# A change to a kernel

A Trainium2 kernel in Tile for eight cores. Each change is traced through the code before it is run; then its result is given, and at the end why.

## The inputs

From the reference program:

~~~python
kernel_name = 'mk_prb_d1_jaxref_r4_2ace6d'
_drawn_inputs = setup_float32
def setup_float32(seed: int=0):
    np.random.seed(seed)
    _w = jnp.asarray
    def _L0_attn_setup():
        import jax, jax.numpy as jnp
        import numpy as np
        HEADS = 16
        DIM_HEAD = 64
        SEG = 128
        P = 16
        def rmsnorm(x, g, eps=1e-06):
            var = jnp.mean(x * x, axis=-1, keepdims=True)
            return x * jax.lax.rsqrt(var + eps) * g
        key = jax.random.key(0)
        ks = jax.random.split(key, 6)
        B, S, D = (2, 1024, 256)
        inner = HEADS * DIM_HEAD
        return {'x': jax.random.normal(ks[0], (B, S, D), jnp.float32), 'gamma': jnp.ones((D,), jnp.float32), 'w_qkv': jax.random.normal(ks[1], (D, inner * 3), jnp.float32) * D ** (-0.5), 'w_out': jax.random.normal(ks[2], (inner, D), jnp.float32) * inner ** (-0.5), 'pm_k': jax.random.normal(ks[3], (HEADS, P, DIM_HEAD), jnp.float32) * 0.02, 'pm_v': jax.random.normal(ks[4], (HEADS, P, DIM_HEAD), jnp.float32) * 0.02}
    _L0_attn_in = _L0_attn_setup()
    def _L0_ffn_setup():
        import jax, jax.numpy as jnp
        import numpy as np
        B, T, D = (2, 256, 256)
        H, DK, K = (8, 128, 8)
        NKEYS = 64
        NEXP = NKEYS * NKEYS
        def _rmsnorm(x, w, eps=1e-06):
            inv = jax.lax.rsqrt(jnp.mean(x * x, axis=-1, keepdims=True) + eps)
            return x * inv * w
        key = jax.random.key(0)
        ks = jax.random.split(key, 5)
        return {'x': jax.random.normal(ks[0], (B, T, D), jnp.float32), 'w_q': jax.random.normal(ks[1], (H * 2 * DK, D), jnp.float32) * 0.02, 'keys': jax.random.normal(ks[2], (H, NKEYS, 2, DK), jnp.float32) * 0.02, 'expert_down': jax.random.normal(ks[3], (NEXP, D), jnp.float32) * 0.02, 'expert_up': jax.random.normal(ks[4], (NEXP, D), jnp.float32) * 0.02, 'norm_w': jnp.ones((D,), jnp.float32)}
    _L0_ffn_in = _L0_ffn_setup()
    _d = {'L0_attn_x': _L0_attn_in['x'], 'L0_attn_gamma': _L0_attn_in['gamma'], 'L0_attn_w_qkv': _L0_attn_in['w_qkv'], 'L0_attn_w_out': _L0_attn_in['w_out'], 'L0_attn_pm_k': _L0_attn_in['pm_k'], 'L0_attn_pm_v': _L0_attn_in['pm_v'], 'L0_ffn_w_q': _L0_ffn_in['w_q'], 'L0_ffn_keys': _L0_ffn_in['keys'], 'L0_ffn_expert_down': _L0_ffn_in['expert_down'], 'L0_ffn_expert_up': _L0_ffn_in['expert_up'], 'L0_ffn_norm_w': _L0_ffn_in['norm_w']}
    _x0 = _d['L0_attn_x']
    _d['L0_attn_x'] = jax.random.normal(jax.random.fold_in(jax.random.key(0), 1), (2, 2048, 256), dtype=_x0.dtype)
    del _x0
    return _d
def setup_float32(seed=0):
    import zlib
    import numpy as np
    out = dict(_drawn_inputs(seed))
    spreads = {'L0_attn_gamma': (1.0, 0.6), 'L0_ffn_norm_w': (1.0, 0.6)}
    factors = {'L0_attn_pm_k': 64.0,
     'L0_attn_pm_v': 200.0,
     'L0_ffn_w_q': 6.012,
     'L0_ffn_keys': 5.944,
     'L0_ffn_expert_down': 6.048,
     'L0_ffn_expert_up': 5.892,
     'L0_attn_w_qkv': 8.0,
     'L0_attn_w_out': 8.0}
    for name, (base, spread) in spreads.items():
        noise = np.random.default_rng([zlib.crc32(name.encode()), seed]).standard_normal(out[name].shape)
        drawn = base * np.exp(spread * noise) if base else spread * noise
        out[name] = jnp.asarray(drawn.astype(out[name].dtype))
    for name, factor in factors.items():
        out[name] = (out[name] * factor).astype(out[name].dtype)
    return out
def setup_inputs():
    return {k: jnp.asarray(v).astype(jnp.bfloat16) for k, v in setup_float32(0).items()}
~~~

## The kernel

This version passes the check below.

~~~python
import concourse.bass as bass
import concourse.tile as tile
from concourse import mybir
F32 = mybir.dt.float32
F16 = mybir.dt.float16
BF16 = mybir.dt.bfloat16
I32 = mybir.dt.int32
I16 = mybir.dt.int16
U16 = mybir.dt.uint16
ALU = mybir.AluOpType
ACT = mybir.ActivationFunctionType
AX = mybir.AxisListType
NEG = -1.0e30
TT = 4
def input_shard_spec():
    return {"L0_attn_x": ("core_a", ("core_b", "hbm"), None)}
def kernel(tc, ins, outs):
    nc = tc.nc
    x = ins["L0_attn_x"]
    out = outs[0]
    cp = tc.alloc_tile_pool(name="const", bufs=1)
    at = tc.alloc_tile_pool(name="at", bufs=1)
    lw = tc.alloc_tile_pool(name="lw", bufs=1)
    early = tc.alloc_tile_pool(name="early", bufs=1, side="right")
    pd = tc.alloc_tile_pool(name="pd", bufs=2, side="right", space=bass.MemoryType.PSUM)
    po = tc.alloc_tile_pool(name="po", bufs=2, space=bass.MemoryType.PSUM)
    ps = tc.alloc_tile_pool(name="ps", bufs=4, space=bass.MemoryType.PSUM)
    def mm_bank():
        return ps.tile([128, 512], F32, tag="mm", name="mm", bufs=4)
    def d_bank():
        return pd.tile([128, 512], F32, tag="d", name="d", bufs=2)
    def o_bank(shape, name, dt=F32):
        return po.tile(shape, dt, tag="o", name=name, bufs=2)
    E = mybir.EngineType
    manual = tc.manual_schedule(engines={E.PE, E.Activation, E.DVE, E.Pool, E.SP})
    manual.__enter__()
    x_sb = cp.tile([128, TT, 256], BF16, name="x_sb")
    nc.sync.dma_start(out=x_sb[:], in_=x[:, :, :].flatten_outer_dims().rearrange("(t p) d -> p t d", p=128))
    gam = cp.tile([128, 2], BF16, name="gam")
    nrm = cp.tile([128, 2], BF16, name="nrm")
    with nc.allow_non_contiguous_dma("tiny per-partition vectors"):
        nc.scalar.dma_start(out=gam[:], in_=ins["L0_attn_gamma"][:].rearrange("(c p) -> p c", p=128))
        nc.scalar.dma_start(out=nrm[:], in_=ins["L0_ffn_norm_w"][:].rearrange("(c p) -> p c", p=128))
    wqkv = lw.tile([128, 2, 3072], BF16, name="wqkv")
    wsrc = ins["L0_attn_w_qkv"][:, :].rearrange("(c p) n -> p c n", p=128)
    def load_w(a, b):
        nc.sync.dma_start(out=wqkv[:, :, a:b], in_=wsrc[:, :, a:b])
    keysT = early.tile([128, 8, 64, 2], BF16, name="keysT")
    nc.sync.dma_start_transpose(out=keysT[:].rearrange("p h k s -> p (h k s)"), in_=ins["L0_ffn_keys"][:, :, :, :].rearrange("h k s d -> (h k s) d"))
    wq_sb = early.tile([128, 16, 256], BF16, name="wq_sb")
    for n in range(2):
        nc.sync.dma_start(out=wq_sb[:, 8 * n : 8 * n + 8, :], in_=ins["L0_ffn_w_q"][n * 1024 : (n + 1) * 1024, :].rearrange("(g p) d -> p g d", p=128))
    pmk_sb = cp.tile([128, 2, 2, 64], BF16, name="pmk_sb")
    pmv_sb = cp.tile([128, 2, 64], BF16, name="pmv_sb")
    pk = ins["L0_attn_pm_k"][:, :, :].rearrange("(g h) p d -> (h p) g d", g=2)
    pv = ins["L0_attn_pm_v"][:, :, :].rearrange("(g h) p d -> (h p) g d", g=2)
    for dup in range(2):
        nc.scalar.dma_start(out=pmk_sb[:, :, dup, :], in_=pk)
    nc.scalar.dma_start(out=pmv_sb[:], in_=pv)
    load_w(0, 512)
    load_w(1024, 1536)
    downT = lw.tile([128, 2, 4096], BF16, name="downT")
    for n in range(2):
        for d in range(2):
            nc.sync.dma_start_transpose(out=downT[:, d, n * 2048 : (n + 1) * 2048], in_=ins["L0_ffn_expert_down"][n * 2048 : (n + 1) * 2048, d * 128 : (d + 1) * 128])
    load_w(2048, 3072)
    load_w(512, 1024)
    load_w(1536, 2048)
    wout = cp.tile([128, 8, 256], BF16, name="wout")
    nc.sync.dma_start(out=wout[:], in_=ins["L0_attn_w_out"][:, :].rearrange("(c p) d -> p c d", p=128))
    up_sb = cp.tile([128, 32, 256], BF16, name="up_sb")
    nc.sync.dma_start(out=up_sb[:], in_=ins["L0_ffn_expert_up"][:, :].rearrange("(c r) d -> r c d", r=128))
    def diag(dt, name):
        t = cp.tile([128, 128], dt, name=name)
        nc.gpsimd.memset(t[:], 0.0)
        nc.gpsimd.affine_select(out=t[:], in_=t[:], pattern=[[-1, 128]], compare_op=ALU.not_equal, fill=1.0, base=0, channel_multiplier=1)
        return t
    mhalf = cp.tile([128, TT], F32, name="mhalf")
    nc.gpsimd.memset(mhalf[:], -0.5)
    id32 = diag(F32, "id32")
    iota_k = early.tile([128, 8, 64], I32, name="iota_k")
    nc.gpsimd.iota(iota_k[:], pattern=[[0, 8], [1, 64]], base=0, channel_multiplier=0)
    idb = diag(BF16, "idb")
    pmkbd = cp.tile([128, 8, 2, 16], BF16, name="pmkbd")
    nc.gpsimd.memset(pmkbd[:], 0.0)
    maskr = cp.tile([128, 4, 128], BF16, name="maskr")
    nc.gpsimd.memset(maskr[:], 0.0)
    nc.gpsimd.affine_select(out=maskr[:], in_=maskr[:], pattern=[[0, 4], [-1, 128]], compare_op=ALU.is_ge, fill=NEG, base=0, channel_multiplier=1)
    st = cp.tile([128, TT, 6], F32, name="st")
    mv = cp.tile([128, TT, 2], F32, name="mv")
    for t in range(TT):
        nc.vector.bn_stats(out=st[:, t, :], in_=x_sb[:, t, :])
        nc.vector.bn_aggr(out=mv[:, t, :], in_=st[:, t, :])
    ve = cp.tile([128, TT], F32, name="ve")
    dd = cp.tile([128, TT], F32, name="dd")
    rstd = cp.tile([128, TT], F32, name="rstd")
    nc.vector.tensor_scalar(out=ve[:], in0=mv[:, :, 1], scalar1=1e-5, scalar2=1e-6, op0=ALU.add, op1=ALU.mult)
    nc.vector.tensor_tensor(out=dd[:], in0=ve[:], in1=mv[:, :, 1], op=ALU.add)
    nc.gpsimd.tensor_tensor(out=rstd[:], in0=dd[:], in1=mhalf[:], op=ALU.pow)
    g32 = cp.tile([128, 2, 2], F32, name="g32")
    nc.vector.tensor_copy(out=g32[:, 0, :], in_=gam[:])
    nc.vector.tensor_copy(out=g32[:, 1, :], in_=nrm[:])
    y = early.tile([128, TT, 256], F32, name="y")
    for t in range(TT):
        nc.vector.tensor_scalar(out=y[:, t, :], in0=x_sb[:, t, :], scalar1=mv[:, t, 0:1], scalar2=rstd[:, t : t + 1], op0=ALU.subtract, op1=ALU.mult)
    hT = cp.tile([128, 2, 512], F16, name="hT")
    xT = cp.tile([128, 2, 512], F16, name="xT")
    yp = [mm_bank(), mm_bank()]
    for c in range(2):
        for t in range(TT):
            nc.tensor.transpose(yp[c][:, t * 128 : (t + 1) * 128], y[:, t, c * 128 : (c + 1) * 128], id32[:])
    def to_xT(c):
        for g in range(2):
            nc.vector.tensor_scalar(out=xT[:, c, g * 256 : (g + 1) * 256].rearrange("p (h w q) -> p w h q", h=2, w=2), in0=yp[c][:, g * 256 : (g + 1) * 256].rearrange("p (w h q) -> p w h q", h=2, w=2),
                                    scalar1=g32[:, 1, c : c + 1], scalar2=None, op0=ALU.mult)
    def to_hT(c):
        nc.scalar.activation(out=hT[:, c, :], in_=yp[c][:], func=ACT.Copy, scale=g32[:, 0, c : c + 1])
    to_hT(0)
    to_xT(1)
    to_hT(1)
    to_xT(0)
    V = at.tile([128, TT, 16, 65], BF16, name="V")
    nc.gpsimd.memset(V[:, :, :, 64:65], 1.0)
    blk = cp.tile([128, 8], F32, name="blk")
    pmvbd = cp.tile([128, 2, 8, 65], BF16, name="pmvbd")
    iota16 = cp.tile([128, 16, 128], I16, name="iota16")
    def late_constants():
        nc.gpsimd.memset(blk[:], 1.0)
        nc.gpsimd.affine_select(out=blk[:], in_=blk[:], pattern=[[-16, 8]], compare_op=ALU.is_ge, fill=0.0, base=0, channel_multiplier=1)
        nc.gpsimd.affine_select(out=blk[:], in_=blk[:], pattern=[[16, 8]], compare_op=ALU.is_ge, fill=0.0, base=15, channel_multiplier=-1)
        nc.gpsimd.tensor_copy(out=pmvbd[:, 0, :, 64], in_=blk[:])
        nc.gpsimd.tensor_copy(out=pmvbd[:, 1, :, 64], in_=blk[:])
        for h in range(8):
            nc.gpsimd.tensor_scalar(out=pmvbd[:, :, h, 0:64], in0=pmv_sb[:], scalar1=blk[:, h : h + 1], scalar2=None, op0=ALU.mult)
        nc.gpsimd.iota(iota16[:], pattern=[[1, 16], [0, 128]], base=0, channel_multiplier=0)
    M = early.tile([128, 2, 1024], F16, name="M")
    def key_matrix():
        for n in range(2):
            for c in range(2):
                mp = mm_bank()
                for g in range(8):
                    hs = n * 8 + g
                    nc.tensor.matmul(mp[:, g * 64 : (g + 1) * 64], lhsT=wq_sb[:, hs, c * 128 : (c + 1) * 128], rhs=keysT[:, hs // 2, :, hs % 2], start=True, stop=True)
                if c:
                    nc.vector.tensor_copy(out=M[:, c, n * 512 : (n + 1) * 512], in_=mp[:])
                else:
                    nc.scalar.copy(out=M[:, c, n * 512 : (n + 1) * 512], in_=mp[:])
    fin = cp.tile([128, TT, 64], F32, name="fin")
    xnat = xT[:].rearrange("p c (g h w q) -> p c g w h q", g=2, w=2, h=2)
    r16 = cp.tile([128, 256], I16, name="r16")
    c16x = cp.tile([128, 2, 256], I16, name="c16x")
    fsb = cp.tile([128, 256], BF16, name="fsb")
    def topk(t):
        sk = early.tile([128, 16, 64], I32, name="sk", bufs=2)
        v = early.tile([128, 8, 2, 8], F32, name="v", bufs=2)
        sp = [d_bank(), d_bank()]
        for n in range(2):
            for c in range(2):
                nc.tensor.matmul(sp[n][:], lhsT=xT[:, c, t * 128 : (t + 1) * 128], rhs=M[:, c, n * 512 : (n + 1) * 512], start=c == 0, stop=c == 1)
        yield
        for n in range(2):
            nc.vector.scalar_tensor_tensor(
                out=sk[:, n * 8 : (n + 1) * 8, :].rearrange("p a b -> p (a b)"), in0=sp[n][:].bitcast(I32), scalar=-64,
                in1=iota_k[:].rearrange("p a b -> p (a b)"), op0=ALU.bitwise_and, op1=ALU.bitwise_or)
            for hs in range(n * 8, n * 8 + 8):
                nc.vector.max(out=v[:, hs // 2, hs % 2, :], in_=sk[:, hs, :].bitcast(F32))
            if n == 0:
                yield
        ii = early.tile([128, 8, 2, 8], I32, name="ii", bufs=2)
        nc.vector.tensor_single_scalar(out=ii[:].rearrange("p a b c -> p (a b c)"), in_=v[:].rearrange("p a b c -> p (a b c)").bitcast(I32), scalar=63, op=ALU.bitwise_and)
        i1 = early.tile([128, 8, 8], F32, name="i1", bufs=2)
        nc.gpsimd.tensor_scalar(out=i1[:], in0=ii[:, :, 0, :], scalar1=64.0, scalar2=8192.0, op0=ALU.mult, op1=ALU.add)
        i2 = early.tile([128, 8, 8], F32, name="i2", bufs=2)
        nc.gpsimd.tensor_copy(out=i2[:], in_=ii[:, :, 1, :])
        cand = early.tile([128, 8, 28], F32, name="cand", bufs=2)
        ee = early.tile([128, 8, 28], F32, name="ee", bufs=2)
        for (eng, o, a, b) in ((nc.vector, cand, v[:, :, 0, :], v[:, :, 1, :]), (nc.gpsimd, ee, i1[:], i2[:])):
            eng.tensor_tensor(out=o[:, :, 0:16].rearrange("p h (a b) -> p h a b", a=2), in0=a[:, :, 0:2].unsqueeze(3).to_broadcast([128, 8, 2, 8]),
                              in1=b.unsqueeze(2).to_broadcast([128, 8, 2, 8]), op=ALU.add)
            eng.tensor_tensor(out=o[:, :, 16:28].rearrange("p h (a b) -> p h a b", a=6), in0=a[:, :, 2:8].unsqueeze(3).to_broadcast([128, 8, 6, 2]),
                              in1=b[:, :, 0:2].unsqueeze(2).to_broadcast([128, 8, 6, 2]), op=ALU.add)
        key = early.tile([128, 8, 28, 2], U16, name="key", bufs=2)
        nc.gpsimd.tensor_scalar(out=key[:, :, :, 0].bitcast(BF16), in0=cand[:], scalar1=0.0, scalar2=None, op0=ALU.max)
        yield
        top = early.tile([128, 8, 8], F32, name="top", bufs=2)
        for h in range(8):
            nc.vector.max(out=top[:, h, :], in_=cand[:, h, :])
        yield
        ge = early.tile([128, 8, 28], F32, name="ge", bufs=2)
        nc.vector.tensor_tensor(out=ge[:], in0=cand[:], in1=top[:, :, 7:8].to_broadcast([128, 8, 28]), op=ALU.is_ge)
        nc.vector.tensor_tensor(out=key[:, :, :, 1], in0=ge[:], in1=ee[:], op=ALU.mult)
        for h in range(8):
            nc.vector.max(out=fin[:, t, h * 8 : (h + 1) * 8], in_=key[:, h, :, :].rearrange("p a b -> p (a b)").bitcast(F32))
        yield
        if t % 2 == 1:
            g = t // 2
            fp = o_bank([128, 128], "fp")
            nc.tensor.transpose(fp[:], fin[:, 2 * g : 2 * g + 2, :].rearrange("p t k -> p (t k)"), id32[:])
            pair = fp[:].bitcast(U16).rearrange("p (u two) -> p u two", two=2)
            sl = slice(g * 128, (g + 1) * 128)
            nc.vector.tensor_scalar(out=c16x[:, 0, sl].bitcast(U16), in0=pair[:, :, 1], scalar1=7, scalar2=31, op0=ALU.logical_shift_right, op1=ALU.bitwise_and)
            nc.vector.tensor_single_scalar(out=r16[:, sl].bitcast(U16), in_=pair[:, :, 1], scalar=127, op=ALU.bitwise_and)
            nc.vector.tensor_copy(out=fsb[:, sl], in_=pair[:, :, 0].bitcast(BF16))
            nc.gpsimd.tensor_single_scalar(out=c16x[:, 1, sl], in_=c16x[:, 0, sl], scalar=-16.0, op=ALU.add)
        yield
    G = cp.tile([128, 32, 512], BF16, name="G")
    B = [cp.tile([128, 32, 128], BF16, name=f"B{g}") for g in range(2)]
    y_sb = cp.tile([128, TT, 256], BF16, name="y_sb")
    A = [None, None]
    dview = downT[:].rearrange("p d (c r) -> p d c r", c=32)
    def activations(g):
        sl = slice(g * 256, (g + 1) * 256)
        for cp_ in range(16):
            dp = d_bank()
            for c2 in range(2):
                for d in range(2):
                    nc.tensor.matmul(dp[:, c2 * 256 : (c2 + 1) * 256], lhsT=dview[:, d, 2 * cp_ + c2, :], rhs=xnat[:, d, g], start=d == 0, stop=d == 1)
            nc.scalar.activation(out=G[:, 2 * cp_ : 2 * cp_ + 2, sl], in_=dp[:].rearrange("p (c t) -> p c t", c=2), func=ACT.Gelu)
            yield
    def onehots_b(g):
        sl = slice(g * 128, (g + 1) * 128)
        for i in range(2):
            csl = slice(16 * i, 16 * i + 16)
            nc.vector.tensor_tensor(out=B[g][:, csl, :], in0=c16x[:, i : i + 1, sl].to_broadcast([128, 16, 128]), in1=iota16[:], op=ALU.is_equal)
            yield
            for n in range(4):
                csl = slice(16 * i + 4 * n, 16 * i + 4 * n + 4)
                nc.gpsimd.tensor_tensor(out=B[g][:, csl, :], in0=B[g][:, csl, :], in1=fsb[:, sl].unsqueeze(1).to_broadcast([128, 4, 128]), op=ALU.mult)
                yield
    def onehots_a(g):
        sl = slice(g * 128, (g + 1) * 128)
        r16x = cp.tile([128, 8, 128], I16, name="r16x")
        for i in range(8):
            nc.gpsimd.tensor_single_scalar(out=r16x[:, i], in_=r16[:, sl], scalar=-16.0 * i, op=ALU.add)
        yield
        for i in range(8):
            nc.vector.tensor_tensor(out=A[g][:, 16 * i : 16 * i + 16, :], in0=r16x[:, i : i + 1].to_broadcast([128, 16, 128]), in1=iota16[:], op=ALU.is_equal)
            yield
    def select(g, pool, bank, ubs):
        for ub in ubs:
            w16 = pool.tile([128, 2, 32, 16], BF16, name="w16", bufs=2)
            for half in range(2):
                for u in range(half * 8, half * 8 + 8):
                    for h in range(2):
                        psl = slice(h * 64, h * 64 + 64)
                        nc.tensor.matmul(bank[:, h, u * 32 : (u + 1) * 32], lhsT=A[g][psl, :, ub * 16 + u], rhs=B[g][psl, :, ub * 16 + u], start=True, stop=True)
                us = slice(half * 8, half * 8 + 8)
                nc.scalar.copy(out=w16[:, :, :, us].rearrange("p h c u -> p h u c"), in_=bank[:, :, half * 256 : (half + 1) * 256].rearrange("p h (u c) -> p h u c", u=8))
            gh = G[:].rearrange("p c (w h q) -> p w h c q", w=TT, h=2)[:, g * 2 + ub // 4, :, :, (ub % 4) * 16 : (ub % 4) * 16 + 16]
            nc.vector.tensor_tensor(out=gh, in0=w16[:], in1=gh, op=ALU.mult)
            yield
    def chain(*gens):
        for x_ in gens:
            yield from x_
    def drain(gen, n=1000):
        for _ in range(n):
            if next(gen, "end") == "end":
                return
    OT = cp.tile([128, 8, 512], BF16, name="OT")
    def values(t):
        for n in range(2):
            vp = mm_bank()
            for c in range(2):
                nc.tensor.matmul(vp[:], lhsT=hT[:, c, t * 128 : (t + 1) * 128], rhs=wqkv[:, c, 2048 + n * 512 : 2048 + (n + 1) * 512], start=c == 0, stop=c == 1)
            nc.scalar.copy(out=V[:, t, n * 8 : (n + 1) * 8, 0:64], in_=vp[:].rearrange("p (h d) -> p h d", d=64))
    QK, S_, P_, PT_, PM = {}, {}, {}, {}, {}
    def qk(hp):
        QK[hp] = []
        for o, nm in ((0, "q"), (1024, "k")):
            pp = mm_bank()
            for c in range(2):
                nc.tensor.matmul(pp[:], lhsT=wqkv[:, c, o + hp * 128 : o + (hp + 1) * 128], rhs=hT[:, c, :], start=c == 0, stop=c == 1)
            t_ = at.tile([128, 512], F16, name=nm, bufs=4)
            nc.scalar.copy(out=t_[:], in_=pp[:])
            QK[hp].append(t_)
    def score(hp):
        g, j = hp // 4, hp % 4
        if j == 0:
            PM[g] = (at.tile([128, 4, 4, 2, 16], F32, name="pmS"), at.tile([128, 4, 4, 2], F32, name="mx", bufs=2), at.tile([128, 4, 4, 2], F32, name="nm", bufs=2))
        pmS, mx, nm_ = PM[g]
        q, k = QK[hp]
        sbs = [mm_bank(), mm_bank()]
        S_[hp] = sbs
        pmp = o_bank([128, 4, 2, 16], "pmp")
        for w in range(TT):
            nc.tensor.matmul(pmp[:, w].rearrange("p a b -> p (a b)"), lhsT=q[:, w * 128 : (w + 1) * 128], rhs=pmkbd[:, hp, :, :].rearrange("p a b -> p (a b)"), start=True, stop=True)
        for h2 in range(2):
            nc.tensor.matmul(sbs[h2][:], lhsT=idb[:], rhs=maskr[:].rearrange("p a b -> p (a b)"), start=True, stop=False)
        for w in range(TT):
            wsl = slice(w * 128, (w + 1) * 128)
            for h2 in range(2):
                psl = slice(h2 * 64, h2 * 64 + 64)
                nc.tensor.matmul(sbs[h2][:, wsl], lhsT=q[psl, wsl], rhs=k[psl, wsl], start=False, stop=w == TT - 1)
        nc.scalar.copy(out=pmS[:, j].rearrange("p a b c -> p (a b c)"), in_=pmp[:].rearrange("p a b c -> p (a b c)"))
        nc.vector.tensor_reduce(out=mx[:, j], in_=pmp[:], axis=AX.X, op=ALU.max)
        mm = at.tile([128, 4, 2], F32, name="mmx", bufs=2)
        for h2 in range(2):
            nc.vector.tensor_reduce(out=mm[:, :, h2], in_=sbs[h2][:].rearrange("p (w k) -> p w k", w=4), axis=AX.X, op=ALU.max)
        nc.vector.tensor_tensor(out=mx[:, j], in0=mx[:, j], in1=mm[:], op=ALU.max)
        nc.vector.tensor_single_scalar(out=nm_[:, j], in_=mx[:, j], scalar=-0.125, op=ALU.mult)
    def soft(hp):
        g, j = hp // 4, hp % 4
        P = at.tile([128, 4, 2, 128], BF16, name="P", bufs=2)
        for h2 in range(2):
            for w in range(TT):
                nc.scalar.activation(out=P[:, w, h2, :], in_=S_[hp][h2][:, w * 128 : (w + 1) * 128], func=ACT.Exp, bias=PM[g][2][:, j, w, h2 : h2 + 1], scale=0.125)
        PT_[hp] = at.tile([128, 4, 2, 128], BF16, tag=f"PT{j}", name=f"PT{j}")
        nc.sync.dma_start_transpose(out=PT_[hp][:].rearrange("p w h i -> p (w h) i"), in_=P[:].rearrange("p w h j -> p (w h j)"))
    def soft_pm(g):
        pmS, mx, _ = PM[g]
        nc.vector.tensor_tensor(out=pmS[:].rearrange("p a b c d -> p (a b c) d"), in0=pmS[:].rearrange("p a b c d -> p (a b c) d"),
                                in1=mx[:].rearrange("p a b c -> p (a b c)").unsqueeze(2).to_broadcast([128, 32, 16]), op=ALU.subtract)
        Pp = at.tile([128, 4, 4, 32], BF16, name="Pp")
        nc.scalar.activation(out=Pp[:].rearrange("p w j x -> p j w x"), in_=pmS[:].rearrange("p j w a b -> p j w (a b)"), func=ACT.Exp, scale=0.125)
        PT_[g, "pm"] = at.tile([128, 4, 128], BF16, name="PpT", bufs=2)
        nc.sync.dma_start_transpose(out=PT_[g, "pm"][:], in_=Pp[:].rearrange("p w j x -> p (w j x)"))
    def mix(g):
        PpT = PT_[g, "pm"]
        for jj in range(2):
            O = at.tile([128, 2, 4, 128], BF16, name="O", bufs=2)
            for j2 in range(2):
                j = jj * 2 + j2
                hp = g * 4 + j
                for wh in range(2):
                    ob = o_bank([128, 2, 2, 65], "ob")
                    for w2 in range(2):
                        w = wh * 2 + w2
                        nc.tensor.matmul(ob[:, w2, :, :].rearrange("p h e -> p (h e)"), lhsT=PpT[:, w, :],
                                         rhs=pmvbd[:, g, 2 * j : 2 * j + 2, :].rearrange("p h e -> p (h e)"), start=w2 == 0, stop=False)
                    for w2 in range(2):
                        w = wh * 2 + w2
                        for h2 in range(2):
                            nc.tensor.matmul(ob[:, w2, h2, :], lhsT=PT_[hp][:, w, h2, :], rhs=V[:, w, hp * 2 + h2, :], start=False, stop=w2 == 1 and h2 == 1)
                    rz = at.tile([128, 2, 2], F32, name="rz", bufs=2)
                    nc.vector.reciprocal(out=rz[:], in_=ob[:, :, :, 64])
                    nc.vector.tensor_tensor(out=O[:, j2, wh * 2 : wh * 2 + 2, :].rearrange("p w (h d) -> p w h d", h=2), in0=ob[:, :, :, 0:64],
                                            in1=rz[:].unsqueeze(3).to_broadcast([128, 2, 2, 64]), op=ALU.mult)
                    if wh == 1 and j2 == 1:
                        nc.sync.dma_start_transpose(out=OT[:, g * 4 + jj * 2 : g * 4 + jj * 2 + 2, :].rearrange("p j (w n) -> p (j w) n", w=4), in_=O[:].rearrange("p j w x -> p (j w x)"))
                    yield
    def step(gen, n=1):
        drain(gen, n)
    T = [topk(t) for t in range(TT)]
    key_matrix()
    qk(0)
    step(T[0])
    for g in range(2):
        kp2 = o_bank([128, 128], "kp2", BF16)
        nc.tensor.transpose(kp2[:], pmk_sb[:, g, :, :].rearrange("p a d -> p (a d)"), idb[:])
        kv = kp2[:].rearrange("p (j h q) -> p j h q", j=4, h=2)
        for h2 in range(2):
            psl = slice(h2 * 64, h2 * 64 + 64)
            nc.scalar.copy(out=pmkbd[psl, g * 4 : g * 4 + 4, h2, :], in_=kv[psl, :, h2, :])
    step(T[0])
    qk(1)
    score(0)
    step(T[0])
    late_constants()
    soft(0)
    step(T[1])
    step(T[0])
    qk(2)
    score(1)
    step(T[0])
    soft(1)
    step(T[1], 2)
    qk(3)
    score(2)
    step(T[2])
    step(T[1])
    soft(2)
    step(T[1])
    step(T[2])
    score(3)
    values(0)
    step(T[2])
    soft(3)
    values(1)
    step(T[1])
    B0 = onehots_b(0)
    step(B0)
    step(T[2])
    step(T[3])
    step(B0, 2)
    soft_pm(0)
    values(2)
    step(T[2])
    step(T[3])
    values(3)
    step(B0, 3)
    step(T[3])
    step(B0, 4)
    D = chain(activations(0), activations(1))
    m0 = mix(0)
    qk(4)
    step(D, 3)
    qk(5)
    step(D, 3)
    step(T[3])
    step(m0, 2)
    step(D, 3)
    qk(6)
    step(T[3])
    step(m0, 2)
    step(D, 3)
    score(4)
    qk(7)
    step(T[3], 2)
    early.release()
    a0 = tc.alloc_tile_pool(name="a0", bufs=1, side="right", reuse_waits="tile")
    A[0] = a0.tile([128, 128, 128], BF16, name="A0")
    A0 = onehots_a(0)
    step(A0)
    step(m0, 2)
    step(D, 3)
    step(A0, 2)
    step(m0, 2)
    step(D, 3)
    step(A0, 2)
    step(D, 6)
    score(5)
    step(A0, 4)
    drain(D)
    drain(A0)
    lw.release()
    a1 = tc.alloc_tile_pool(name="a1", bufs=1, reuse_waits="tile")
    A[1] = a1.tile([128, 128, 128], BF16, name="A1")
    pd.release()
    pw = tc.alloc_tile_pool(name="pw", bufs=1, side="right", space=bass.MemoryType.PSUM, reuse_waits="tile")
    wbank = pw.tile([128, 2, 512], F32, name="wbank")
    W0 = select(0, a1, wbank, range(8))
    B1 = onehots_b(1)
    A1 = onehots_a(1)
    m1 = mix(1)
    soft(4)
    soft(5)
    step(W0)
    score(6)
    drain(B1)
    step(W0)
    soft(6)
    score(7)
    step(W0)
    soft(7)
    step(A1, 2)
    step(W0)
    soft_pm(1)
    step(A1)
    step(W0)
    step(A1)
    step(m1, 2)
    step(W0)
    step(A1)
    step(m1, 2)
    step(W0)
    step(A1)
    step(m1, 2)
    step(W0)
    step(A1)
    step(m1, 2)
    drain(m1)
    ps.release()
    po.release()
    pf = tc.alloc_tile_pool(name="pf", bufs=1, space=bass.MemoryType.PSUM, reuse_waits="tile")
    acc = [pf.tile([128, 256], F32, tag=f"acc{t}", name=f"acc{t}") for t in range(TT)]
    def proj(t, first):
        for hp in range(8):
            nc.tensor.matmul(acc[t][:], lhsT=OT[:, hp, t * 128 : (t + 1) * 128], rhs=wout[:, hp, :], start=first and hp == 0, stop=not first and hp == 7)
    def combine(t, first):
        for c in range(32):
            nc.tensor.matmul(acc[t][:], lhsT=G[:, c, t * 128 : (t + 1) * 128], rhs=up_sb[:, c, :], start=first and c == 0, stop=not first and c == 31)
            if c == 15:
                yield
        yield
    def finish(t):
        nc.vector.tensor_tensor(out=y_sb[:, t, :], in0=acc[t][:], in1=x_sb[:, t, :], op=ALU.add)
    W1 = select(1, a1, wbank, range(8))
    C = [combine(t, t < 2) for t in range(TT)]
    step(C[0], 2)
    drain(A1)
    step(C[1])
    step(W1)
    proj(0, False)
    finish(0)
    step(W1)
    step(C[1])
    step(W1)
    proj(1, False)
    finish(1)
    step(W1)
    proj(2, True)
    step(W1)
    proj(3, True)
    step(W1)
    step(C[2])
    step(W1)
    step(C[2])
    step(W1)
    finish(2)
    drain(C[3])
    finish(3)
    manual.__exit__(None, None, None)
    a0.release()
    gx = tc.alloc_tile_pool(name="gx", bufs=1, side="right", reuse_waits="tile")
    every = gx.tile([128, 8, TT, 256], BF16, name="every")
    dst = out[:, :, :].flatten_outer_dims().rearrange("(r t p) d -> p r t d", r=8, t=TT)
    with tc.collective(replica_groups=[list(range(8))], shared_outs=[every[:]], sems=TT) as cc:
        for t in range(TT):
            cc.remote_dma_broadcast_einops(every[:, :, t, :], y_sb[:, t, :], remote_sem=cc.sems[t], repeat="R p d -> S p R d")
        for t in range(TT):
            cc.wait_inc(cc.sems[t], 16, acquire=[every[:, :, t, :]])
    for t in range(TT):
        nc.sync.dma_start(out=dst[:, :, t, :], in_=every[:, :, t, :])
    gx.release()
    a1.release()
    at.release()
    pf.release()
    pw.release()
    cp.release()
~~~

## The check

Each version is built for the chip and then run in the instruction-level simulator with its race detector on. The run must end, and the outputs must be finite and agree with the reference within bounds. A version can fail by a data race, a semaphore race, a deadlock, NaN or inf, wrong values, a read of memory that it has not written, or a refusal by the build. The simulator fills memory that was never written with NaN and refuses most reads of bytes that still belong to an earlier tile. Tile gives a tile its slot at its first write; tiles of one tag take their slots in the order in which the code first writes them, while other ready work may be reordered; a deadlock over slots is found when the kernel is built.

## Change 1, to the kernel above

~~~diff
--- before.py
+++ after.py
@@ -21,6 +21,7 @@
     cp = tc.alloc_tile_pool(name="const", bufs=1)
     at = tc.alloc_tile_pool(name="at", bufs=1)
     lw = tc.alloc_tile_pool(name="lw", bufs=1)
+    a0 = tc.alloc_tile_pool(name="a0", bufs=1, side="right")
     early = tc.alloc_tile_pool(name="early", bufs=1, side="right")
     pd = tc.alloc_tile_pool(name="pd", bufs=2, side="right", space=bass.MemoryType.PSUM)
     po = tc.alloc_tile_pool(name="po", bufs=2, space=bass.MemoryType.PSUM)
@@ -66,10 +67,6 @@
     load_w(2048, 3072)
     load_w(512, 1024)
     load_w(1536, 2048)
-    wout = cp.tile([128, 8, 256], BF16, name="wout")
-    nc.sync.dma_start(out=wout[:], in_=ins["L0_attn_w_out"][:, :].rearrange("(c p) d -> p c d", p=128))
-    up_sb = cp.tile([128, 32, 256], BF16, name="up_sb")
-    nc.sync.dma_start(out=up_sb[:], in_=ins["L0_ffn_expert_up"][:, :].rearrange("(c r) d -> r c d", r=128))
     def diag(dt, name):
         t = cp.tile([128, 128], dt, name=name)
         nc.gpsimd.memset(t[:], 0.0)
@@ -100,15 +97,15 @@
     g32 = cp.tile([128, 2, 2], F32, name="g32")
     nc.vector.tensor_copy(out=g32[:, 0, :], in_=gam[:])
     nc.vector.tensor_copy(out=g32[:, 1, :], in_=nrm[:])
-    y = early.tile([128, TT, 256], F32, name="y")
+    y = [at.tile([128, 2, 256], F32, tag="P", name=f"y{i}", bufs=2) for i in range(2)]
     for t in range(TT):
-        nc.vector.tensor_scalar(out=y[:, t, :], in0=x_sb[:, t, :], scalar1=mv[:, t, 0:1], scalar2=rstd[:, t : t + 1], op0=ALU.subtract, op1=ALU.mult)
+        nc.vector.tensor_scalar(out=y[t // 2][:, t % 2, :], in0=x_sb[:, t, :], scalar1=mv[:, t, 0:1], scalar2=rstd[:, t : t + 1], op0=ALU.subtract, op1=ALU.mult)
     hT = cp.tile([128, 2, 512], F16, name="hT")
     xT = cp.tile([128, 2, 512], F16, name="xT")
     yp = [mm_bank(), mm_bank()]
     for c in range(2):
         for t in range(TT):
-            nc.tensor.transpose(yp[c][:, t * 128 : (t + 1) * 128], y[:, t, c * 128 : (c + 1) * 128], id32[:])
+            nc.tensor.transpose(yp[c][:, t * 128 : (t + 1) * 128], y[t // 2][:, t % 2, c * 128 : (c + 1) * 128], id32[:])
     def to_xT(c):
         for g in range(2):
             nc.vector.tensor_scalar(out=xT[:, c, g * 256 : (g + 1) * 256].rearrange("p (h w q) -> p w h q", h=2, w=2), in0=yp[c][:, g * 256 : (g + 1) * 256].rearrange("p (w h q) -> p w h q", h=2, w=2),
@@ -204,9 +201,9 @@
             nc.gpsimd.tensor_single_scalar(out=c16x[:, 1, sl], in_=c16x[:, 0, sl], scalar=-16.0, op=ALU.add)
         yield
     G = cp.tile([128, 32, 512], BF16, name="G")
-    B = [cp.tile([128, 32, 128], BF16, name=f"B{g}") for g in range(2)]
     y_sb = cp.tile([128, TT, 256], BF16, name="y_sb")
-    A = [None, None]
+    A = [a0.tile([128, 128, 128], BF16, name="A0"), None]
+    B = [a0.tile([128, 32, 128], BF16, name="B0"), None]
     dview = downT[:].rearrange("p d (c r) -> p d c r", c=32)
     def activations(g):
         sl = slice(g * 256, (g + 1) * 256)
@@ -236,16 +233,17 @@
         for i in range(8):
             nc.vector.tensor_tensor(out=A[g][:, 16 * i : 16 * i + 16, :], in0=r16x[:, i : i + 1].to_broadcast([128, 16, 128]), in1=iota16[:], op=ALU.is_equal)
             yield
-    def select(g, pool, bank, ubs):
-        for ub in ubs:
-            w16 = pool.tile([128, 2, 32, 16], BF16, name="w16", bufs=2)
-            for half in range(2):
-                for u in range(half * 8, half * 8 + 8):
-                    for h in range(2):
-                        psl = slice(h * 64, h * 64 + 64)
-                        nc.tensor.matmul(bank[:, h, u * 32 : (u + 1) * 32], lhsT=A[g][psl, :, ub * 16 + u], rhs=B[g][psl, :, ub * 16 + u], start=True, stop=True)
-                us = slice(half * 8, half * 8 + 8)
-                nc.scalar.copy(out=w16[:, :, :, us].rearrange("p h c u -> p h u c"), in_=bank[:, :, half * 256 : (half + 1) * 256].rearrange("p h (u c) -> p h u c", u=8))
+    def select(g, banks):
+        for ub in range(8):
+            w16 = a0.tile([128, 2, 32, 16], BF16, name="w16", bufs=2)
+            wb = [banks(ub), banks(ub)]
+            for u in range(16):
+                for h in range(2):
+                    psl = slice(h * 64, h * 64 + 64)
+                    nc.tensor.matmul(wb[h][:, u * 32 : (u + 1) * 32], lhsT=A[g][psl, :, ub * 16 + u], rhs=B[g][psl, :, ub * 16 + u], start=True, stop=True)
+            for h in range(2):
+                nc.scalar.copy(out=w16[:, h].rearrange("p c u -> p u c"), in_=wb[h][:].rearrange("p (u c) -> p u c", u=16))
+            yield
             gh = G[:].rearrange("p c (w h q) -> p w h c q", w=TT, h=2)[:, g * 2 + ub // 4, :, :, (ub % 4) * 16 : (ub % 4) * 16 + 16]
             nc.vector.tensor_tensor(out=gh, in0=w16[:], in1=gh, op=ALU.mult)
             yield
@@ -341,6 +339,7 @@
     def step(gen, n=1):
         drain(gen, n)
     T = [topk(t) for t in range(TT)]
+    D = chain(activations(0), activations(1))
     key_matrix()
     qk(0)
     step(T[0])
@@ -366,99 +365,94 @@
     step(T[1], 2)
     qk(3)
     score(2)
-    step(T[2])
     step(T[1])
     soft(2)
+    values(0)
     step(T[1])
-    step(T[2])
     score(3)
-    values(0)
-    step(T[2])
-    soft(3)
     values(1)
     step(T[1])
+    soft(3)
     B0 = onehots_b(0)
+    A0 = onehots_a(0)
     step(B0)
+    values(2)
+    step(B0, 5)
+    soft_pm(0)
+    values(3)
+    drain(B0)
+    step(A0)
+    m0 = mix(0)
+    step(D, 4)
+    step(A0, 2)
+    step(D, 4)
+    step(m0, 2)
+    step(A0)
+    step(D, 4)
+    step(m0, 2)
+    step(A0)
     step(T[2])
-    step(T[3])
-    step(B0, 2)
-    soft_pm(0)
-    values(2)
-    step(T[2])
-    step(T[3])
-    values(3)
-    step(B0, 3)
-    step(T[3])
-    step(B0, 4)
-    D = chain(activations(0), activations(1))
-    m0 = mix(0)
+    step(D, 4)
     qk(4)
-    step(D, 3)
-    qk(5)
-    step(D, 3)
-    step(T[3])
     step(m0, 2)
-    step(D, 3)
-    qk(6)
-    step(T[3])
-    step(m0, 2)
-    step(D, 3)
-    score(4)
-    qk(7)
-    step(T[3], 2)
-    early.release()
-    a0 = tc.alloc_tile_pool(name="a0", bufs=1, side="right", reuse_waits="tile")
-    A[0] = a0.tile([128, 128, 128], BF16, name="A0")
-    A0 = onehots_a(0)
-    step(A0)
-    step(m0, 2)
-    step(D, 3)
     step(A0, 2)
     step(m0, 2)
-    step(D, 3)
     step(A0, 2)
-    step(D, 6)
+    score(4)
+    step(T[2])
+    W0 = select(0, lambda ub: mm_bank() if ub % 2 else d_bank())
+    step(W0)
+    soft(4)
+    qk(5)
+    step(T[2])
+    step(W0, 2)
+    step(T[2])
     score(5)
-    step(A0, 4)
+    step(W0, 2)
+    step(T[2])
+    soft(5)
+    step(T[3])
+    qk(6)
+    step(W0, 2)
+    step(T[3])
+    score(6)
+    step(W0, 2)
+    step(T[3])
+    soft(6)
+    step(W0, 2)
+    qk(7)
+    step(T[3])
+    step(W0, 2)
+    score(7)
+    step(T[3])
+    soft(7)
+    step(W0, 2)
+    step(T[3])
+    early.release()
+    ld = tc.alloc_tile_pool(name="ld", bufs=1, side="right", reuse_waits="tile")
+    wout = ld.tile([128, 8, 256], BF16, name="wout")
+    nc.sync.dma_start(out=wout[:], in_=ins["L0_attn_w_out"][:, :].rearrange("(c p) d -> p c d", p=128))
+    up_sb = ld.tile([128, 32, 256], BF16, name="up_sb")
+    nc.sync.dma_start(out=up_sb[:], in_=ins["L0_ffn_expert_up"][:, :].rearrange("(c r) d -> r c d", r=128))
+    soft_pm(1)
+    drain(W0)
+    step(D, 4)
+    m1 = mix(1)
+    step(m1, 2)
+    step(D, 4)
+    step(m1, 2)
+    step(D, 4)
+    step(m1, 2)
+    step(D, 4)
+    step(m1, 2)
     drain(D)
-    drain(A0)
+    drain(m1)
     lw.release()
     a1 = tc.alloc_tile_pool(name="a1", bufs=1, reuse_waits="tile")
     A[1] = a1.tile([128, 128, 128], BF16, name="A1")
-    pd.release()
-    pw = tc.alloc_tile_pool(name="pw", bufs=1, side="right", space=bass.MemoryType.PSUM, reuse_waits="tile")
-    wbank = pw.tile([128, 2, 512], F32, name="wbank")
-    W0 = select(0, a1, wbank, range(8))
-    B1 = onehots_b(1)
-    A1 = onehots_a(1)
-    m1 = mix(1)
-    soft(4)
-    soft(5)
-    step(W0)
-    score(6)
-    drain(B1)
-    step(W0)
-    soft(6)
-    score(7)
-    step(W0)
-    soft(7)
-    step(A1, 2)
-    step(W0)
-    soft_pm(1)
-    step(A1)
-    step(W0)
-    step(A1)
-    step(m1, 2)
-    step(W0)
-    step(A1)
-    step(m1, 2)
-    step(W0)
-    step(A1)
-    step(m1, 2)
-    step(W0)
-    step(A1)
-    step(m1, 2)
-    drain(m1)
+    B[1] = a1.tile([128, 32, 128], BF16, name="B1")
+    drain(onehots_b(1))
+    drain(onehots_a(1))
     ps.release()
     po.release()
     pf = tc.alloc_tile_pool(name="pf", bufs=1, space=bass.MemoryType.PSUM, reuse_waits="tile")
@@ -474,32 +468,31 @@
         yield
     def finish(t):
         nc.vector.tensor_tensor(out=y_sb[:, t, :], in0=acc[t][:], in1=x_sb[:, t, :], op=ALU.add)
-    W1 = select(1, a1, wbank, range(8))
+    W1 = select(1, lambda ub: d_bank() if ub % 2 else pf.tile([128, 512], F32, tag="w", name="w", bufs=2))
     C = [combine(t, t < 2) for t in range(TT)]
     step(C[0], 2)
-    drain(A1)
-    step(C[1])
-    step(W1)
     proj(0, False)
     finish(0)
-    step(W1)
-    step(C[1])
-    step(W1)
+    step(C[1], 2)
     proj(1, False)
     finish(1)
     step(W1)
     proj(2, True)
-    step(W1)
+    step(W1, 2)
     proj(3, True)
-    step(W1)
+    step(W1, 2)
+    step(W1, 2)
+    step(W1, 2)
     step(C[2])
-    step(W1)
+    step(W1, 2)
     step(C[2])
-    step(W1)
+    step(W1, 2)
     finish(2)
+    drain(W1)
     drain(C[3])
     finish(3)
     manual.__exit__(None, None, None)
+    ld.release()
     a0.release()
     gx = tc.alloc_tile_pool(name="gx", bufs=1, side="right", reuse_waits="tile")
     every = gx.tile([128, 8, TT, 256], BF16, name="every")
@@ -515,5 +508,5 @@
     a1.release()
     at.release()
     pf.release()
-    pw.release()
+    pd.release()
     cp.release()
~~~

### Trace

1. Hunks in order.
 - `a0` is opened at the start on the right side, under `early`.
 - The `wout` and `up_sb` loads leave `cp`; they return late in a new pool `ld`.
 - `y` becomes two F32 tiles of `at`, tag "P", bufs 2.
 - `A[0]` and `B[0]` become `a0` tiles; `B[1]` becomes an `a1` tile.
 - `select` takes two banks per `ub` from a function, two yields per `ub`; `w16` moves to `a0`.
 - `D` is made early. The whole step order is rewritten: T[2], T[3] late, D and m0 early.
 - `pd` lives to the end; `pw`/`wbank` goes; `pf` gets tag "w", bufs 2. `ld` and `pd` are released at the end.

2. SBUF bytes per partition at the peak (cp, at, lw, a0, early), small tiles rounded to 32.
 - cp: 5472 up to `g32`; hT+xT 4096; blk, pmvbd, iota16 6208; fin, r16, c16x, fsb 3072; G 32768; y_sb 2048; OT 8192; r16x 2048. Sum 63904.
 - at: V 8320, q/k 8192, pmS 2048, mx+nm 512, mmx 64, P 4096, PT0-3 8192, Pp 1024, PpT 2048, O 4096, rz 64. Sum 38656.
 - lw: 12288+16384 = 28672. a0: 32768+8192+4096 = 45056.
 - early without `y`: 2048+8192+2048+4096+8192+1024+1024+1024+3584+1792+512+1792 = 35328.
 - Total 211616. The Trainium skill's SBUF page gives about 208 KiB usable. It fits by about 1,200 bytes. Later `ld` (20480) replaces early and `a1` (40960) replaces lw: 209056. Space closes.

3. PSUM: pd 2, po 2, ps 4 make 8 banks. After `ps` and `po` go, `pf` holds acc0-3 and two "w" banks, 6, beside pd's 2: 8 again.

4. Does `y` in tag "P" collide with `soft`'s P? Each `y` tile is 2·256·4 = 2048 bytes, P is 4·2·128·2 = 2048. The last readers of `y` are the transposes into `yp`, issued before `soft(0)`, so the slots free in order.

5. Is every one-hot written before `select` reads it? `onehots_a` yields 1+8 = 9; A0 steps are 1, 2, 1, 1, 2, 2 = 9, all before `step(W0)`. B0 has 10 yields and is drained. T[1] is stepped 1, 2, 1, 1, 1 = 6, so its last part writes `c16x` and `r16` for g=0 before `step(B0)`. W0 multiplies G of tokens 0-255; D has made 4+4+4+4 = 16 steps, all of `activations(0)`. The sources are in place.

6. The "d" tag has two slots. Users now: topk's `sp` pair, `activations`' `dp`, and select's even `ub`. T[0] step 3 reads both its banks before T[1] step 1 takes them; T[1] reaches step 3 before any D. The first twelve `dp` tiles alternate with Gelu reads issued directly after each. Nothing sticks there.

7. The next stretch as written is `step(T[2])`, `step(D, 4)`, `qk(4)`, `step(m0, 2)`, `step(A0, 2)`, `step(m0, 2)`, `step(A0, 2)`, `score(4)`, `step(T[2])`. T[2] has not been stepped before, since its earlier steps were all removed. Its step 1 runs `sp = [d_bank(), d_bank()]` with four matmuls and yields, so sp[0] and sp[1] hold both "d" slots.

8. `step(D, 4)` then runs trips 13 to 16 of `activations(0)`, each `dp = d_bank()` with a matmul into it. Trip 13 needs a slot held by sp. What frees sp[0]? Its only reader is `nc.vector.scalar_tensor_tensor(... in0=sp[n][:].bitcast(I32) ...)` for n=0, in T[2] step 2, issued after `score(4)`. sp[1]'s reader is a step later still.

9. Could VectorE get to that reader while TensorE waits? `tc.manual_schedule(engines={E.PE, E.Activation, E.DVE, ...})` names both engines, so each keeps the written order. VectorE's work before the reader includes m0: `nc.vector.reciprocal(out=rz[:], in_=ob[:, :, :, 64])`. m0 is not exhausted: `mix` yields 8 times and only 4 steps are spent. Its `ob` matmuls are on TensorE after trip 13's matmul. Likewise `score(4)`'s `tensor_reduce` of `pmp` and `sbs` reads TensorE results issued after the D matmuls.

10. The cycle: TensorE trip 13 of D waits for sp[0]'s release; the release waits for VectorE's T[2] step 2; in VectorE's order that follows m0's reciprocal; the reciprocal waits for an `ob` matmul that TensorE issues after trip 13. No line breaks it: `mm` and `o` banks are separate, and no other reader of sp exists. In the earlier version T[3]'s third step, which read its last bank, came before the first D step, so the cycle did not arise.

11. Does the same pattern hit the later mixtures? W0 step 1 (ub 0, d banks) comes after T[2] step 2 and before step 3; VectorE has nothing between those two that needs TensorE, so sp[1] is freed. T[3] step 1 follows ub 2's scalar copies. Step 2 of T[3] is followed by `score(6)`, then `step(W0, 2)`: ub 3's multiply and ub 4's matmuls, the latter waiting on sp[1], freed by T[3] step 3; the VectorE work between needs only TensorE and ScalarE work issued before ub 4. These places move on.

12. The tail: W1 takes 1+2·6 = 13 steps, so ub 0-5 have multiplied and ub 6's matmuls are out before `drain(W1)`. C[2] needs tokens 256-383 of G, `g*2 + ub//4` = 2, ub 0-3; its first step comes after W1 step 9, when ub 0-3 have multiplied. C[3] runs after the drain. The order of values holds.

13. Weighing: space, values and the late tail close. The cycle of steps 7 to 10 depends on no timing, only on the written order with two slots, and it is met when the kernel is built. The one uncertainty is how strictly the manual schedule pins VectorE's order, since a free scheduler could move the sp read ahead. The forecast is a deadlock over the "d" slots.

Verdict before the run: it deadlocks (chance of passing: 7 in 100).

### Result

The version deadlocked.

~~~text
concourse.bass_interp.DeadlockException: Deadlock detected!
Tile d_779 (needed by I-780, InstMatmult from kernel.py::214) is waiting for a slot of tag 'd' (without tag= or offset=, a tile's tag is its name) of pool 'pd' (bufs=2); all of that tag's slots are held by d_773, d_774.
If the tiles on a line above must be live at the same time, raise bufs= for their tag or give some of them another tag.
Core 0, ins I-781, InstMatmult from kernel.py::214 deadlocked waiting for instruction I-780, InstMatmult from kernel.py::214 to start in instruction I-781
Core 0, ins I-782, InstMatmult from kernel.py::214 deadlocked waiting for instruction I-781, InstMatmult from kernel.py::214 to start in instruction I-782
Core 0, ins I-784, InstActivation from kernel.py::215 deadlocked waiting for instruction I-781, InstMatmult from kernel.py::214 to complete in instruction I-784
Core 0, ins I-784, InstActivation from kernel.py::215 deadlocked waiting for instruction I-783, InstMatmult from kernel.py::214 to complete in instruction I-784
Core 0, ins I-787, InstMatmult from kernel.py::214 deadlocked waiting for instruction I-786, InstMatmult from concourse/kernel
~~~

## Trying a fix

Steps 7 to 10 of the trace found this fault: d_773 and d_774 are the `sp` pair of T[2], and d_779, first written by I-780, is the `dp` of trip 13. T[2] must take the two slots only after trip 16; no earlier VectorE order needs changing.

~~~diff
--- before.py
+++ after.py
@@ -392,6 +392,6 @@
     step(m0, 2)
     step(A0)
+    step(D, 4)
     step(T[2])
-    step(D, 4)
     qk(4)
     step(m0, 2)
~~~

Trips 13 to 16 now cycle the slots through their own Gelu reads, and T[2] takes them afterwards. The next user is ub 0 of W0: sp[0] is read before it, and sp[1] by T[2] step 3, with no VectorE work between that depends on ub 0. T[3] and ub 4 meet in the same way. Space and tile counts stay unchanged. The remaining risk is an unseen fault in the rewritten later order. Chance of passing: 84 in 100.

The patched version passed the check.

The run confirms the cure: the patched version passed, though it was not run on a chip. T[2] now takes the two "d" slots after trip 16, and the order of VectorE's work is unchanged. The patch keeps the whole change and gives up only the chance for T[2]'s four score matmuls to be issued ahead of trips 13 to 16. The try's "must" is too strong: by the same rule, `step(T[2], 3)` in place of `step(T[2])` before `step(D, 4)` would also free both slots ahead of trip 13, since VectorE would then read both banks before the later m0 work. That form would change VectorE's order, and it was not run.

## Why change 1 failed

The deciding rule comes from the message: a tile waits for its tag's slot while every slot of that tag is held. With two engines kept in written order, such a wait closes into a cycle when the read that frees the slot stands behind work that needs the waiting instruction or one after it on its engine.

Before the change, T[2] and T[3] had each made their third step, which reads the last bank, before the first `step(D, 3)`.

On a chip. The build stops while the instructions are being ordered, so no program exists and nothing reaches a chip.

The trace in hindsight. The forecast was right. Step 8 decided it, with step 7's pair and step 9's VectorE order. The recounts agree: 209056 bytes in the later layout, 9 A0 steps, 16 D steps, 13 W1 steps.

Step 6 is false in two places. It says that T[0] step 3 reads both its banks, but the `yield` after n=0 lets step 2 read the first bank and step 3 only the second. And the users of "d" are said to include "select's even `ub`", but that holds for W0. W1 uses `d_bank() if ub % 2`, so there it is the odd ones. The finding depends on neither. In step 1, `A[0]` does not become an `a0` tile, since it was one before; the change makes that pool and tile earlier.

Step 9's "keeps the written order" was a reading of `manual_schedule`, with no printed rule behind it. The deadlock and the pass after one reordering fit it and settle step 13's doubt. The patched version also passed through step 11's later stretch and step 12's tail, which it leaves as written.

To carry over. When a change moves generator steps in a manually ordered kernel, count the live tiles of each shared tag at every new allocation. Check that the readers freeing a slot do not stand, on their engine, behind work that needs the waiting instruction or one after it on its engine.
